# Position phase: alternating direction of the key-tile walk, with the key tile kept across query-quarter boundaries

A Trainium2 kernel in raw Bass, reviewed for correctness before it was run.

## The reference

~~~python
import numpy as np
import jax
import jax.numpy as jnp
def _softmax(x, axis=-1):
    return jax.nn.softmax(x, axis=axis)
def _gelu(x):
    return jax.nn.gelu(x, approximate=True)
def _silu(x):
    return jax.nn.silu(x)
def _sigmoid(x):
    return jax.nn.sigmoid(x)
def _layernorm(x, axis=-1, eps=1e-05):
    m = jnp.mean(x, axis=axis, keepdims=True)
    v = jnp.var(x, axis=axis, keepdims=True)
    return (x - m) / jnp.sqrt(v + eps)
def _scatter_add(tgt, idx, src, axis=0):
    return tgt.at[idx].add(src)
def _segment_sum(src, seg, n):
    return jax.ops.segment_sum(src, seg, n)
kernel_name = 'mk_seq_preln_d1_jaxref_r4_521079'
def setup_inputs(seed: int=0):
    np.random.seed(seed)
    _w = jnp.asarray
    def _L0_attn_setup():
        import jax, jax.numpy as jnp
        import numpy as np
        import math
        HIDDEN = 256
        HEADS = 16
        HEAD_DIM = HIDDEN // HEADS
        MAX_POS = 512
        BATCH = 2
        SEQ = 512
        key = jax.random.key(seed)
        ks = jax.random.split(key, 8)
        s = 0.02
        return {'hidden_states': jax.random.normal(ks[0], (BATCH, SEQ, HIDDEN), jnp.float32), 'Wq': jax.random.normal(ks[1], (HIDDEN, HIDDEN), jnp.float32) * s, 'bq': jnp.zeros((HIDDEN,), jnp.float32), 'Wk': jax.random.normal(ks[2], (HIDDEN, HIDDEN), jnp.float32) * s, 'bk': jnp.zeros((HIDDEN,), jnp.float32), 'Wv': jax.random.normal(ks[3], (HIDDEN, HIDDEN), jnp.float32) * s, 'bv': jnp.zeros((HIDDEN,), jnp.float32), 'dist_emb': jax.random.normal(ks[4], (2 * MAX_POS - 1, HEAD_DIM), jnp.float32) * s}
    _L0_attn_in = _L0_attn_setup()
    def _L0_ffn_setup():
        import jax, jax.numpy as jnp
        import numpy as np
        TOP_K = 2
        key = jax.random.key(seed)
        ks = jax.random.split(key, 7)
        B, L, D, H, E, S = (2, 512, 256, 128, 16, 512)
        s = lambda fan_in: (1.0 / np.sqrt(fan_in)).astype(np.float32)
        return {'x': jax.random.normal(ks[0], (B, L, D), jnp.float32), 'gate_w': jax.random.normal(ks[1], (E, D), jnp.float32) * s(D), 'w1': jax.random.normal(ks[2], (E, H, D), jnp.float32) * s(D), 'w2': jax.random.normal(ks[3], (E, D, H), jnp.float32) * s(H), 'sfc1': jax.random.normal(ks[4], (S, D), jnp.float32) * s(D), 'sfc2': jax.random.normal(ks[5], (S, D), jnp.float32) * s(D), 'sfc3': jax.random.normal(ks[6], (D, S), jnp.float32) * s(S)}
    _L0_ffn_in = _L0_ffn_setup()
    _d = {'L0_attn_hidden_states': _L0_attn_in['hidden_states'], 'L0_attn_Wq': _L0_attn_in['Wq'], 'L0_attn_bq': _L0_attn_in['bq'], 'L0_attn_Wk': _L0_attn_in['Wk'], 'L0_attn_bk': _L0_attn_in['bk'], 'L0_attn_Wv': _L0_attn_in['Wv'], 'L0_attn_bv': _L0_attn_in['bv'], 'L0_attn_dist_emb': _L0_attn_in['dist_emb'], 'L0_ffn_gate_w': _L0_ffn_in['gate_w'], 'L0_ffn_w1': _L0_ffn_in['w1'], 'L0_ffn_w2': _L0_ffn_in['w2'], 'L0_ffn_sfc1': _L0_ffn_in['sfc1'], 'L0_ffn_sfc2': _L0_ffn_in['sfc2'], 'L0_ffn_sfc3': _L0_ffn_in['sfc3']}
    _x0 = _d['L0_attn_hidden_states']
    _d['L0_attn_hidden_states'] = jax.random.normal(jax.random.fold_in(jax.random.key(seed), 1), (8, 1024, 256), dtype=_x0.dtype)
    del _x0
    return _d
def reference(L0_attn_hidden_states, L0_attn_Wq, L0_attn_bq, L0_attn_Wk, L0_attn_bk, L0_attn_Wv, L0_attn_bv, L0_attn_dist_emb, L0_ffn_gate_w, L0_ffn_w1, L0_ffn_w2, L0_ffn_sfc1, L0_ffn_sfc2, L0_ffn_sfc3):
    def _L0_attn_ref(hidden_states, Wq, bq, Wk, bk, Wv, bv, dist_emb):
        import jax, jax.numpy as jnp
        import numpy as np
        import math
        HIDDEN = 256
        HEADS = 16
        HEAD_DIM = HIDDEN // HEADS
        MAX_POS = 512
        BATCH = 2
        SEQ = 512
        B, S, H = hidden_states.shape
        q = (hidden_states @ Wq.T + bq).reshape(B, S, HEADS, HEAD_DIM)
        k = (hidden_states @ Wk.T + bk).reshape(B, S, HEADS, HEAD_DIM)
        v = (hidden_states @ Wv.T + bv).reshape(B, S, HEADS, HEAD_DIM)
        scores = jnp.einsum('bqhd,bkhd->bhqk', q, k) / math.sqrt(HEAD_DIM)
        pos_q = jnp.arange(S)
        distance = pos_q[:, None] - pos_q[None, :]
        pos_emb = dist_emb[MAX_POS - 1 + distance]
        scores = scores + jnp.einsum('bqhd,qkd->bhqk', q, pos_emb)
        scores = scores + jnp.einsum('bkhd,qkd->bhqk', k, pos_emb)
        probs = jax.nn.softmax(scores, axis=-1)
        ctx = jnp.einsum('bhqk,bkhd->bqhd', probs, v)
        return ctx.reshape(B, S, H)
    def _L0_ffn_ref(x, gate_w, w1, w2, sfc1, sfc2, sfc3):
        import jax, jax.numpy as jnp
        import numpy as np
        TOP_K = 2
        B, L, D = x.shape
        E = gate_w.shape[0]
        shared = jnp.einsum('bls,ds->bld', jax.nn.silu(jnp.einsum('bld,sd->bls', x, sfc1)) * jnp.einsum('bld,sd->bls', x, sfc2), sfc3)
        logits = jnp.einsum('bld,ed->ble', x, gate_w)
        top_w, top_idx = jax.lax.top_k(logits, TOP_K)
        top_w = jax.nn.softmax(top_w, axis=-1)
        xf = x.reshape(-1, D)
        T = xf.shape[0]
        idx = top_idx.reshape(T, TOP_K)
        wk = top_w.reshape(T, TOP_K)
        dispatch = jnp.zeros((T, E), xf.dtype).at[jnp.arange(T)[:, None], idx].add(wk)
        h = jax.nn.silu(jnp.einsum('td,ehd->teh', xf, w1))
        moe = jnp.einsum('teh,te,edh->td', h, dispatch, w2)
        return moe.reshape(B, L, D) + shared
    x = L0_attn_hidden_states
    x = x + _L0_attn_ref(_layernorm(x, axis=-1), L0_attn_Wq, L0_attn_bq, L0_attn_Wk, L0_attn_bk, L0_attn_Wv, L0_attn_bv, L0_attn_dist_emb)
    x = x + _L0_ffn_ref(_layernorm(x, axis=-1), L0_ffn_gate_w, L0_ffn_w1, L0_ffn_w2, L0_ffn_sfc1, L0_ffn_sfc2, L0_ffn_sfc3)
    return x
_drawn_inputs = setup_inputs
def setup_inputs(seed=0):
    import zlib
    import numpy as np
    out = dict(_drawn_inputs(seed))
    spreads = {'L0_attn_bq': (0.0, 0.8), 'L0_attn_bk': (0.0, 0.8), 'L0_attn_bv': (0.0, 0.1)}
    factors = {'L0_attn_Wq': 3.877, 'L0_attn_Wk': 3.768, 'L0_attn_dist_emb': 8.0}
    for name, (base, spread) in spreads.items():
        noise = np.random.default_rng([zlib.crc32(name.encode()), seed]).standard_normal(out[name].shape)
        drawn = base * np.exp(spread * noise) if base else spread * noise
        out[name] = jnp.asarray(drawn.astype(out[name].dtype))
    for name, factor in factors.items():
        out[name] = (out[name] * factor).astype(out[name].dtype)
    return out
~~~

## The kernel before

This version passed the check below.

Parts that the change does not touch are left out, as marked.

~~~python
from contextlib import ExitStack
import numpy as np
import concourse.bass as bass
from concourse import mybir
from concourse.alu_op_type import AluOpType as ALU
FP32 = mybir.dt.float32
BF16 = mybir.dt.bfloat16
U32 = mybir.dt.uint32
ACT = mybir.ActivationFunctionType
AXIS = mybir.AxisListType
P = 128
B, S, D = 8, 1024, 256
H, DH = 16, 16
BH = B * H
HG = H // 2
E, F = 16, 128
SH = 512
MAX_POS = 512
TABLE = 2 * S
EPS = 1e-5
DC = D // P
TOK = 512
TT = TOK // P
GROUPS = B * S // TOK
KT = S // P
PART_A = (0, 0, 0, 1, 1, 2)
PART_B = (0, 1, 2, 0, 1, 0)
ROWS = len(PART_A) * DH
HQ = 64
HK = HQ
ZQ = 256
WIN = HQ + P - 1
def wait_count(engine, semaphore, count):
    if not (isinstance(count, int) and count <= 0):
        engine.wait_ge(semaphore, count)
def wait_apart(engine, semaphore, count, passed):
# ... lines 37 to 39 left out
def all_groups(engine, group):
    group(0, 0, True)
    with engine.Fori(0, GROUPS // 2 - 1) as i:
        group(i * 2 + 1, 1, True)
        group(i * 2 + 2, 0, True)
    group(GROUPS - 1, 1, False)
def tokens_of(tensor, g):
    return tensor.rearrange("b (c t p) d -> (b c) p t d", c=S // TOK, p=P)[bass.ds(g, 1)].rearrange("o p t d -> (o p) t d")
def _bank_pair(ctx, nc, name):
    return ctx.enter_context(nc.psum_tensor(name, [P, 2, 512], FP32))
def project(nc, io, scratch):
    WIDE = 2 * DH * TABLE // P
    with ExitStack() as ctx:
        def sb(name, shape, dt=FP32):
            return ctx.enter_context(nc.sbuf_tensor(name, shape, dt))
        def sem(name):
            return ctx.enter_context(nc.semaphore(name))
# ... lines 57 to 75 left out
        psT = ctx.enter_context(nc.psum_tensor("p_psT", [P, DC, TOK], FP32))
        psQK = ctx.enter_context(nc.psum_tensor("psQK", [P, 4, TOK], FP32))
        psV = ctx.enter_context(nc.psum_tensor("psV", [P, TT, D], FP32))
# ... lines 79 to 88 left out
        STORES = 3 * 6 + 1
        with nc.Block() as block:
            @block.sync
            def _(sp):
# ... lines 93 to 117 left out
                for bias, name in ((bias_q, "bq"), (bias_k, "bk")):
                    with nc.allow_non_contiguous_dma(reason="256 biases, once"):
                        sp.dma_start(bias[:, :], io[name].rearrange("(c p) -> p c", p=P)).then_inc(weights_in, 16)
                sp.dma_start(bias_v[:, :], io["bv"].rearrange("(a n) -> a n", a=1).to_broadcast([P, D])).then_inc(weights_in, 16)
# ... lines 122 to 196 left out
                                            ALU.add).then_inc(v_ready, 1)
                    dve.wait_ge(part2, g + 1)
                    nc.vector.tensor_tensor(parts[:, par, 2].rearrange("p a t -> p (a t)"), rest[:, :],
                                            parts[:, par, 1].rearrange("p a t -> p (a t)"), ALU.subtract).then_inc(part3, 1)
                normalise(0, 0)
                dve.wait_ge(weights_in, 7 * 16)
                nc.vector.tensor_scalar(bias_k4[:, :], bias_k[:, :], -0.25, None, ALU.mult).then_inc(bias_set, 1)
                cut_tables()
                all_groups(dve, group)
            @block.tensor
            def _(pe):
                def transpose_x(g, par):
                    pe.wait_ge(xn_ready, g + 1)
                    for c in range(DC):
                        for t in range(TT):
                            ins = nc.tensor.transpose(psT[:, c, t * P:(t + 1) * P], xn[:, par, t, c * P:(c + 1) * P], ident[:, :])
                    ins.then_inc(xT_psum, 1)
                def group(g, par, more):
                    pe.wait_ge(xT_ready, g + 1)
                    wait_count(pe, qk32_ready, g * 4)
                    for slot in range(4):
                        w, half = (wq, wk)[slot // 2], slot % 2
                        for c in range(DC):
                            ins = nc.tensor.matmul(psQK[:, slot, :], w[:, c, half * P:(half + 1) * P], xT[:, par, c, :],
                                                   start=c == 0, stop=c == DC - 1)
                        ins.then_inc(qk_psum, 1)
                    if more:
                        transpose_x(g + 1, 1 - par)
                    wait_count(pe, v_ready, g)
                    for t in range(TT):
                        for c in range(DC):
                            ins = nc.tensor.matmul(psV[:, t, :], xT[:, par, c, t * P:(t + 1) * P], wv[:, c, :],
                                                   start=c == 0, stop=c == DC - 1)
                    ins.then_inc(v_psum, 1)
                pe.wait_ge(weights_in, 7 * 16)
                transpose_x(0, 0)
                all_groups(pe, group)
            @block.scalar
            def _(act):
                def copy_x(g, par):
                    act.wait_ge(xT_psum, g + 1)
                    nc.scalar.activation(xT[:, par], psT[:, :, :], ACT.Copy).then_inc(xT_ready, 1)
                def group(g, par, more):
                    wait_count(act, rest1, g)
                    for slot in range(4):
                        bias, scale = ((bias_q, 1.0), (bias_k4, -0.25))[slot // 2]
                        act.wait_ge(qk_psum, g * 4 + slot + 1)
                        nc.scalar.activation(qk32[:, slot * TOK:(slot + 1) * TOK], psQK[:, slot, :], ACT.Identity,
                                             bias=bias[:, slot % 2:slot % 2 + 1], scale=scale).then_inc(qk32_ready, 1)
                    if more:
                        copy_x(g + 1, 1 - par)
                    act.wait_ge(qk32_ready, g * 4 + 4)
                    wait_count(act, stored[par], g // 2 * STORES * 16)
                    nc.scalar.activation(parts[:, par, 0].rearrange("p a t -> p (a t)"), qk32[:, :], ACT.Copy).then_inc(part1, 1)
                    act.wait_ge(rest1, g + 1)
                    nc.scalar.activation(parts[:, par, 1].rearrange("p a t -> p (a t)"), rest[:, :], ACT.Copy).then_inc(part2, 1)
                act.wait_ge(weights_in, 7 * 16)
                act.wait_ge(bias_set, 1)
                copy_x(0, 0)
                all_groups(act, group)
def position(nc, scratch):
    PER_BLOCK = 4
    QQ = S // (HQ * PER_BLOCK)
    BLOCKS = QQ * KT
    STEPS = 8
    LEAD = 4
    ORDER = [("query", 0), ("query", 1)] + [("key", step) for step in range(LEAD)]
    for step in range(2, STEPS):
        ORDER += [("query", step)] + [("key", step + LEAD - 2)] * (step + LEAD - 2 < STEPS)
    QS, KS = HQ // STEPS, P // STEPS
    PARTS = 8
    PQ = HQ // PARTS
    GROUPS6 = len(PART_A)
    with ExitStack() as ctx:
        def sb(name, shape, dt=FP32):
            return ctx.enter_context(nc.sbuf_tensor(name, shape, dt))
        def sem(name):
            return ctx.enter_context(nc.semaphore(name))
        queries = [sb(f"queries{h}", [ROWS, BH, HQ], BF16) for h in range(PER_BLOCK)]
        keys = sb("keys", [ROWS, 2, BH, HK], BF16)
        falling = [sb(f"falling{i}", [ROWS, WIN], BF16) for i in range(2)]
        rising = [sb(f"rising{i}", [ROWS, WIN], BF16) for i in range(2)]
        z = [sb(f"z{i}", [P, HQ, P]) for i in range(2)]
        q_ps = [_bank_pair(ctx, nc, f"q_ps{i}") for i in range(2)]
        k_ps = [_bank_pair(ctx, nc, f"k_ps{i}") for i in range(2)]
        keys_in = [sem(f"keys_in{half}") for half in range(2)]
        queries_in = [sem(f"queries_in{h}") for h in range(PER_BLOCK)]
        falling_in = [sem(f"falling_in{i}") for i in range(2)]
        rising_in = [sem(f"rising_in{i}") for i in range(2)]
        z_out = [[sem(f"z_out{i}_{part}") for part in range(PARTS)] for i in range(2)]
        pe_passed, sp_passed = sem("z_pe_passed"), sem("z_sp_passed")
        q_terms, q_copied, k_terms, k_added = sem("q_terms"), sem("q_copied"), sem("k_terms"), sem("k_added")
        with nc.Block() as block:
            @block.sync
            def _(sp):
                def load_queries(qq, h):
                    for g in range(GROUPS6):
                        sp.dma_start(queries[h][g * DH:(g + 1) * DH, :, :].rearrange("d (g h) s -> d g (h s)", h=HG),
                                     scratch["q_tiles"][PART_A[g], qq * PER_BLOCK + h].rearrange("g d h s -> d g (h s)")
                                     ).then_inc(queries_in[h], 16)
                def load_keys(kt, half):
                    for g in range(GROUPS6):
                        sp.dma_start(keys[g * DH:(g + 1) * DH, half].rearrange("d (g h) s -> d g (h s)", h=HG),
                                     scratch["k_tiles"][PART_A[g], bass.ds(kt * 2 + half, 1)].rearrange("o g d h s -> d (o g) (h s)")
                                     ).then_inc(keys_in[half], 16)
                def load_falling(qq, kt, h):
                    sp.dma_start(falling[h % 2][:, :], scratch["tables"][0, :, bass.ds(kt * P + (S - HQ - (qq * PER_BLOCK + h) * HQ), WIN)]
                                 ).then_inc(falling_in[h % 2], 16)
                def load_rising(qq, kt, h):
                    sp.dma_start(rising[h % 2][:, :], scratch["tables"][1, :, bass.ds((S - P + (qq * PER_BLOCK + h) * HQ) - kt * P, WIN)]
                                 ).then_inc(rising_in[h % 2], 16)
                def block_of(qq, kt, nxt, last=False):
                    for h in range(PER_BLOCK):
                        m = (kt + qq * KT) * PER_BLOCK + h
                        if h == PER_BLOCK - 1 and not last:
                            for half in range(2):
                                wait_apart(sp, k_terms, m * STEPS + (half + 1) * STEPS // 2, sp_passed)
                                load_keys(nxt[1], half)
                        wait_apart(sp, k_added, (m + 1) * STEPS, sp_passed)
                        for part in range(PARTS):
                            first = qq * PER_BLOCK * HQ + h * HQ + part * PQ
                            sp.dma_start(scratch["z"][first // ZQ][:, first % ZQ:first % ZQ + PQ, bass.ds(kt * P, P)],
                                         z[h % 2][:, part * PQ:(part + 1) * PQ, :]).then_inc(z_out[h % 2][part], 16)
                        load_rising(*((qq, kt) if h < 2 else nxt), (h + 2) % PER_BLOCK)
                        wait_apart(sp, q_terms, (m + 2) * STEPS, sp_passed)
                        load_falling(*((qq, kt) if h < 1 else nxt), (h + 3) % PER_BLOCK)
                        if nxt[0] == qq + 1:
                            for j in ((0, 1), (2,), (3,), ())[h]:
                                load_queries(qq + 1, j)
                for h in range(2):
                    load_queries(0, h)
                    load_falling(0, 0, h)
                    load_rising(0, 0, h)
                for half in range(2):
                    load_keys(0, half)
                for h in range(2, PER_BLOCK):
                    load_queries(0, h)
                sp.wait_ge(q_terms, STEPS)
                load_falling(0, 0, 2)
                for qq in range(QQ):
                    with sp.Fori(0, KT - 1) as kt:
                        block_of(qq, kt, (qq, kt + 1))
                    block_of(qq, KT - 1, (qq + 1, 0) if qq < QQ - 1 else (0, 0), last=qq == QQ - 1)
                for i in range(2):
                    for part in range(PARTS):
                        sp.wait_ge(z_out[i][part], BLOCKS * PER_BLOCK // 2 * 16)
                    sp.wait_ge(falling_in[i], (BLOCKS * PER_BLOCK // 2 + 2 - i) * 16)
                    sp.wait_ge(rising_in[i], (BLOCKS * PER_BLOCK // 2 + 1) * 16)
            @block.tensor
            def _(pe):
                def query_terms(m, h, step):
                    wait_count(pe, q_copied, m * STEPS + step - 1)
                    for i in range(QS):
                        q = step * QS + i
                        ins = nc.tensor.matmul(q_ps[step % 2][:, i // 4, (i % 4) * P:(i % 4 + 1) * P], queries[h][:, :, q],
                                               falling[h % 2][:, HQ - 1 - q:HQ - 1 - q + P], start=True, stop=True)
                    ins.then_inc(q_terms, 1)
                def key_terms(m, h, step):
                    pe.wait_ge(k_added, m * STEPS + max(step - 1, 0))
                    for i in range(KS):
                        k = step * KS + i
                        ins = nc.tensor.matmul(k_ps[step % 2][:, i // 8, (i % 8) * HQ:(i % 8 + 1) * HQ], keys[:, k // HK, :, k % HK],
                                               rising[h % 2][:, P - 1 - k:P - 1 - k + HQ], start=True, stop=True)
                    ins.then_inc(k_terms, 1)
                pe.wait_ge(queries_in[0], GROUPS6 * 16)
                pe.wait_ge(falling_in[0], 16)
                for step in range(STEPS):
                    query_terms(0, 0, step)
                with pe.Fori(0, BLOCKS) as n:
                    for h in range(PER_BLOCK):
                        m = n * PER_BLOCK + h
                        pe.wait_ge(rising_in[h % 2], (n * 2 + h // 2 + 1) * 16)
                        pe.wait_ge(falling_in[(h + 1) % 2], (n * 2 + (h + 1) // 2 + 1) * 16)
                        quarter = n // KT if h < PER_BLOCK - 1 else ((n + 1) % BLOCKS) // KT
                        pe.wait_ge(queries_in[(h + 1) % PER_BLOCK], (quarter + 1) * GROUPS6 * 16)
                        for kind, step in ORDER:
                            if kind == "query":
                                query_terms(m + 1, (h + 1) % PER_BLOCK, step)
                            else:
                                if h == 0 and step % (STEPS // 2) == 0:
                                    pe.wait_ge(keys_in[step // (STEPS // 2)], (n + 1) * GROUPS6 * 16)
                                key_terms(m, h, step)
            @block.scalar
            def _(act):
                def copy(m, h, step):
                    act.wait_ge(q_terms, m * STEPS + step + 1)
                    nc.scalar.activation(z[h % 2][:, step * QS:(step + 1) * QS, :],
                                         q_ps[step % 2][:, :, :].rearrange("p a (q k) -> p (a q) k", k=P), ACT.Copy).then_inc(q_copied, 1)
                for step in range(STEPS):
                    copy(0, 0, step)
                with act.Fori(0, BLOCKS) as n:
                    for h in range(PER_BLOCK):
                        for step in range(STEPS):
                            if step % (STEPS // PARTS) == 0:
                                act.wait_ge(z_out[(h + 1) % 2][step // (STEPS // PARTS)], (n * 2 + (h + 1) // 2) * 16)
                            copy(n * PER_BLOCK + h + 1, (h + 1) % PER_BLOCK, step)
            @block.vector
            def _(dve):
                with dve.Fori(0, BLOCKS) as n:
                    for h in range(PER_BLOCK):
                        m = n * PER_BLOCK + h
                        dve.wait_ge(q_copied, (m + 1) * STEPS)
                        for step in range(STEPS):
                            dve.wait_ge(k_terms, m * STEPS + step + 1)
                            part = z[h % 2][:, :, step * KS:(step + 1) * KS].rearrange("p q k -> p k q")
                            nc.vector.tensor_tensor(part, k_ps[step % 2][:, :, :].rearrange("p a (k q) -> p (a k) q", q=HQ),
                                                    part, ALU.add).then_inc(k_added, 1)
def attend(nc, io, scratch, ctx_all):
    GT = 4
    VW = 32
    HALF = KT // 2
    ZSLOTS = 4
    ROW_DMAS = len(PART_A) + len(PART_B)
    with ExitStack() as ctx:
        def sb(name, shape, dt=FP32):
            return ctx.enter_context(nc.sbuf_tensor(name, shape, dt))
        def sem(name):
            return ctx.enter_context(nc.semaphore(name))
        ident = sb("a_ident", [P, P])
        q_rows = [sb(f"q_rows{i}", [ROWS, S], BF16) for i in range(2)]
        k_rows = [sb(f"k_rows{i}", [ROWS, S], BF16) for i in range(2)]
        z = [sb(f"a_z{i}", [P, S]) for i in range(ZSLOTS)]
        scores = [sb(f"scores{i}", [P, S]) for i in range(GT)]
        minus_max = sb("minus_max", [P, GT])
        probs = [sb(f"probs{i}", [P, S]) for i in range(2)]
        probs_t = [sb(f"probs_t{i}", [P, KT, GT * P]) for i in range(2)]
        v_batch = sb("v_batch", [P, 2, KT, H, DH])
        v_head = [sb(f"v_head{i}", [P, KT, VW]) for i in range(2)]
        pv_sb = sb("pv_sb", [P, P])
        inv_sum = sb("inv_sum", [P, GT])
        qk_ps = [_bank_pair(ctx, nc, f"qk_ps{i}") for i in range(2)]
        pt_ps = [ctx.enter_context(nc.psum_tensor(f"pt_ps{i}", [P, HALF, P], FP32)) for i in range(2)]
        pv_ps = ctx.enter_context(nc.psum_tensor("pv_ps", [P, 512], FP32))
        back_ps = ctx.enter_context(nc.psum_tensor("back_ps", [P, 512], FP32))
        ident_in, v_in, v_head_ready, v_head_set = sem("ident_in"), sem("v_in"), sem("v_head_ready"), sem("v_head_set")
        rows_in = [sem(f"rows_in{i}") for i in range(2)]
        z_in = [sem(f"z_in{i}") for i in range(ZSLOTS)]
        dve_passed, pool_passed = sem("a_dve_passed"), sem("a_pool_passed")
        qk_done, scores_ready, exp_done = sem("qk_done"), sem("scores_ready"), sem("exp_done")
        transposed = [sem(f"transposed{i}") for i in range(2)]
        copied = [sem(f"copied{i}") for i in range(2)]
        pv_done, pv_copied, back_done, inv_ready, ctx_written = (
            sem(n) for n in ("pv_done", "pv_copied", "back_done", "inv_ready", "ctx_written"))
        with nc.Block() as block:
            @block.sync
            def _(sp):
                def load_rows(h, slot, batch):
                    rows, name, pattern = ((q_rows, "q_rows", PART_A), (k_rows, "k_rows", PART_B))[batch // 2]
                    for g in range(batch % 2 * 3, batch % 2 * 3 + 3):
                        sp.dma_start(rows[slot][g * DH:(g + 1) * DH, :],
                                     scratch[name][pattern[g], bass.ds(h // HG, 1), :, bass.ds(h % HG, 1), :].rearrange("g d h s -> (g d) (h s)")
                                     ).then_inc(rows_in[slot], 16)
                def load_z(h, t):
                    sp.dma_start(z[t % ZSLOTS][:, :], scratch["z"][t * P // ZQ][bass.ds(h, 1), t * P % ZQ:t * P % ZQ + P, :].rearrange(
                        "o q k -> (o q) k")).then_inc(z_in[t % ZSLOTS], 16)
                def head(h, slot, last=False):
                    if not last:
                        wait_count(sp, qk_done, h * KT)
                    for t in range(KT):
                        if not last and t < 4:
                            load_rows(h + 1, 1 - slot, t)
                        if not (last and t >= KT - ZSLOTS):
                            sp.wait_ge(scores_ready, h * KT + t + 1)
                            load_z(h + (t + ZSLOTS) // KT, (t + ZSLOTS) % KT)
                sp.dma_start(ident[:, :], io["ident"]).then_inc(ident_in, 16)
                for t in range(ZSLOTS):
                    load_rows(0, 0, t)
                    load_z(0, t)
                head(0, 0)
                with sp.Fori(0, BH // 2 - 1) as i:
                    head(i * 2 + 1, 1)
                    head(i * 2 + 2, 0)
                head(BH - 1, 1, last=True)
            @block.gpsimd
            def _(pool):
                def load_v(b):
# ... lines 473 to 489 left out
                head_v(0, 0)
                with pool.Fori(1, H) as h:
                    head_v(0, h)
                with pool.Fori(1, B) as b:
                    load_v(b)
                    wait_apart(pool, v_in, b * 16 + 16, pool_passed)
                    with pool.Fori(0, H) as h:
                        head_v(b, h)
            @block.tensor
            def _(pe):
                def scores_of(h, t, slot):
                    n = h * KT + t
                    if t == 0:
                        pe.wait_ge(rows_in[slot], (h // 2 + 1) * ROW_DMAS * 16)
                    if isinstance(n, int) and n in (2, 3):
                        pe.wait_ge(scores_ready, n - 1)
                    for c in range(S // 512):
                        ins = nc.tensor.matmul(qk_ps[t % 2][:, c, :], q_rows[slot][:, t * P:(t + 1) * P],
                                               k_rows[slot][:, c * 512:(c + 1) * 512], start=True, stop=True)
                    ins.then_inc(qk_done, 1)
                def transpose_probs(h, t, back=None):
                    n = h * KT + t
                    if isinstance(n, int) and n == 0:
                        pe.wait_ge(exp_done, 1)
                    for half in range(2):
# ... lines 515 to 517 left out
                    for half in range(2):
                        for k in range(HALF):
                            kt = half * HALF + k
                            ins = nc.tensor.transpose(pt_ps[half][:, k, :], probs[t % 2][:, kt * P:(kt + 1) * P], ident[:, :])
                        ins.then_inc(transposed[half], 1)
                def products(g, slot, part):
                    if part == 0:
                        wait_count(pe, pv_copied, g)
                        pe.wait_ge(v_head_ready, g + 1)
                    for kt in range(part * 2, part * 2 + 2):
                        for j in range(GT):
                            ins = nc.tensor.matmul(pv_ps[j * VW:(j + 1) * VW, 0:P], v_head[slot][:, kt, :],
                                                   probs_t[slot][:, kt, j * P:(j + 1) * P], start=kt == 0, stop=kt == KT - 1)
                    if part == GT - 1:
                        ins.then_inc(pv_done, 1)
                def transpose_back(g):
                    nc.tensor.transpose(back_ps[:, 0:P], pv_sb[:, :], ident[:, :]).then_inc(back_done, 1)
                def head(h, slot, first=False, last=False):
                    for t in range(KT):
                        g = h * 2 + t // GT
                        if t < KT - 2:
                            scores_of(h, t + 2, slot)
                        elif not last:
                            scores_of(h + 1, t + 2 - KT, 1 - slot)
                        if t % GT == 0 and not first:
                            products(g - 2, t // GT, GT - 1)
                        elif t % GT > 0 and not (first and t < GT):
                            products(g - 1, 1 - t // GT, t % GT - 1)
                        transpose_probs(h, t, back=g - 2 if t % GT == 2 and not first else None)
                pe.wait_ge(ident_in, 16)
                scores_of(0, 0, 0)
                scores_of(0, 1, 0)
                head(0, 0, first=True)
                with pe.Fori(0, BH // 2 - 1) as i:
                    head(i * 2 + 1, 1)
                    head(i * 2 + 2, 0)
                head(BH - 1, 1, last=True)
                groups = BH * 2
                products(groups - 2, 0, GT - 1)
# ... lines 557 to 567 left out
            def _(act):
# ... lines 569 to 578 left out
                def copy_products(g):
                    act.wait_ge(pv_done, g + 1)
                    nc.scalar.activation(pv_sb[:, :], pv_ps[:, 0:P], ACT.Copy).then_inc(pv_copied, 1)
                def head(h, first=False):
                    for t in range(KT):
                        exponentials(h, t)
                        if t > 0:
                            copy_half(h, t - 1)
                        elif not first:
                            copy_half(h - 1, KT - 1)
                        if t % GT == 0 and not first:
                            copy_products(h * 2 + t // GT - 2)
                head(0, first=True)
                with act.Fori(0, BH // 2 - 1) as i:
                    head(i * 2 + 1)
                    head(i * 2 + 2)
# ... lines 595 to 600 left out
            def _(dve):
# ... lines 602 to 618 left out
                def normalise(h, g, half):
                    dve.wait_ge(inv_ready, g + 1)
                    out = ctx_all[:, bass.ds(h, 1), half * GT:(half + 1) * GT, :].rearrange("p o j d -> p (o j) d")
                    nc.vector.tensor_tensor(out, back[:, :, 0:DH], inv_sum[:, :, None].to_broadcast([P, GT, DH]), ALU.mult
                                            ).then_inc(ctx_written, 1)
                def head(h, first=False, last=False):
                    for t in range(KT):
                        if t < KT - 1:
                            add_positions(h, t + 1)
                        elif not last:
                            add_positions(h + 1, 0)
                        if t % GT == 3 and not first:
                            invert(h * 2 + t // GT - 2)
                        if t > 0:
                            copy_half(h, t - 1)
                        elif not first:
                            copy_half(h - 1, KT - 1)
                        if t % GT == 3 and not first:
                            normalise(h - 1, h * 2 + t // GT - 2, t // GT)
                add_positions(0, 0)
                head(0, first=True)
                with dve.Fori(0, BH // 2 - 1) as i:
                    head(i * 2 + 1)
                    head(i * 2 + 2)
                head(BH - 1, last=True)
                groups = BH * 2
                copy_half(BH - 1, KT - 1)
# ... lines 646 to 648 left out
def mix(nc, io, ctx_all):
    SU = SH // P
    UNITS = SU + E
    with ExitStack() as ctx:
        def sb(name, shape, dt=FP32):
            return ctx.enter_context(nc.sbuf_tensor(name, shape, dt))
        def sem(name):
            return ctx.enter_context(nc.semaphore(name))
# ... lines 657 to 691 left out
        psT = ctx.enter_context(nc.psum_tensor("m_psT", [P, DC, TOK], FP32))
        logits_ps = psT[:, 0, 0:TT * E].rearrange("p (t e) -> p t e", e=E)
        dispatch_ps = psT[0:3 * E, 1, 0:TOK // 2].bitcast(BF16)
        first_ps = [ctx.enter_context(nc.psum_tensor(f"first_ps{i}", [P, TOK], FP32)) for i in range(2)]
        second_ps = [ctx.enter_context(nc.psum_tensor(f"second_ps{i}", [P, TOK], FP32)) for i in range(2)]
        y_ps = ctx.enter_context(nc.psum_tensor("y_ps", [P, TT, D], FP32))
# ... lines 698 to 707 left out
        STAT_STEPS = 2 * TT
        GATE_STEPS = 12 + 2 * TT
# ... lines 710 to 713 left out
        ADD, STATS, AGGREGATE, NORM, TRANSPOSE, LOGITS, TOP, PLACE, GAP_EXP, WEIGHT, HIT, SPREAD, CUT, DISPATCH = (
            1, 2, 3, 4, 6, 8, 9, 10, 11, 12, 13, 14, 15, 17)
        with nc.Block() as block:
            @block.sync
            def _(sp):
# ... lines 719 to 728 left out
                for name, dst in gate_loads + loads:
                    src = io[name]
                    arrived = gate_in if (name, dst) in gate_loads else weights_in
                    if name in ("gate_t", "sfc1_t", "sfc2_t", "sfc3_t"):
                        src = src.rearrange("(c p) n -> p c n", p=P)
# ... lines 734 to 745 left out
            def _(pool):
                nc.gpsimd.memset(minus_half[:, :], -0.5).then_inc(consts_set, 1)
                pool.wait_ge(consts_set, 1)
                with pool.Fori(0, GROUPS) as g:
                    pool.wait_ge(var_ready, g + 1)
                    nc.gpsimd.tensor_tensor(rstd[:, :], var_eps[:, :], minus_half[:, :], ALU.pow).then_inc(rstd_ready, 1)
            @block.vector
            def _(dve):
# ... lines 754 to 834 left out
                def group(g, par, more):
                    for u in range(UNITS):
# ... lines 837 to 839 left out
                        nc.vector.tensor_tensor(hidden[u % 2][:, :], second_ps[u % 2][:, :], silu[u % 2][:, :], ALU.mult
                                                ).then_inc(hidden_ready, 1)
                        if u == 0 and not (isinstance(g, int) and g == 0):
                            output(g - 1, 1 - par)
                        if more:
# ... lines 845 to 851 left out
            def _(pe):
# ... lines 853 to 873 left out
                def unit_products(g, par, u):
                    wait_count(pe, hidden_ready, g * UNITS + u - 1)
                    for c in range(DC):
                        w = sfc1[:, c, u * P:(u + 1) * P] if u < SU else w1[:, c, u - SU, :]
                        nc.tensor.matmul(first_ps[u % 2][:, :], w, xT[par][:, c, :], start=c == 0, stop=c == DC - 1)
                    if u < SU:
                        for c in range(DC):
                            ins = nc.tensor.matmul(second_ps[u % 2][:, :], sfc2[:, c, u * P:(u + 1) * P], xT[par][:, c, :],
                                                   start=c == 0, stop=c == DC - 1)
                    else:
                        if u == SU:
                            pe.wait_ge(dispatch_ready, g + 1)
                        ins = nc.tensor.matmul(second_ps[u % 2][:, :], select[:, u - SU, :], dispatch_t[par][:, :], start=True, stop=True)
                    ins.then_inc(unit_in, 1)
                def unit_output(g, u):
                    pe.wait_ge(hidden_ready, g * UNITS + u + 1)
                    if u == 0:
                        wait_count(pe, y_ready, g)
                    w = sfc3[:, u, :] if u < SU else w2[:, u - SU, :]
                    for t in range(TT):
                        ins = nc.tensor.matmul(y_ps[:, t, :], hidden[u % 2][:, t * P:(t + 1) * P], w,
                                               start=u == 0 and t % 2 == 0, stop=u == UNITS - 1, skip_group_check=True)
                    ins.then_inc(unit_out, 1)
                def group(g, par, more):
                    for u in range(UNITS):
                        unit_products(g, par, u)
                        if u > 0:
                            unit_output(g, u - 1)
                        elif not (isinstance(g, int) and g == 0):
                            unit_output(g - 1, UNITS - 1)
                        if more:
# ... lines 905 to 934 left out
def build(nc, io, phases=("project", "position", "attend", "mix")):
    scratch = {
        "q_rows": nc.dram_tensor("q_rows_all", [3, BH // HG, DH, HG, S], BF16).ap(),
        "k_rows": nc.dram_tensor("k_rows_all", [3, BH // HG, DH, HG, S], BF16).ap(),
        "q_tiles": nc.dram_tensor("q_tiles_all", [3, S // HQ, BH // HG, DH, HG, HQ], BF16).ap(),
        "k_tiles": nc.dram_tensor("k_tiles_all", [3, S // HK, BH // HG, DH, HG, HK], BF16).ap(),
        "tables": nc.dram_tensor("tables", [2, ROWS, TABLE], BF16).ap(),
        "v": nc.dram_tensor("v_all", [B, P, KT, D], FP32).ap(),
        "z": [nc.dram_tensor(f"z_all{i}", [BH, ZQ + 1, S], FP32).ap() for i in range(S // ZQ)],
# ... lines 944 to 946 left out
    with nc.sbuf_tensor("ctx_all", [P, BH, KT, DH], FP32) as ctx_all:
        attend(nc, io, scratch, ctx_all)
        mix(nc, io, ctx_all)
def kernel(L0_attn_hidden_states, L0_attn_Wq, L0_attn_bq, L0_attn_Wk, L0_attn_bk, L0_attn_Wv, L0_attn_bv,
           L0_attn_dist_emb, L0_ffn_gate_w, L0_ffn_w1, L0_ffn_w2, L0_ffn_sfc1, L0_ffn_sfc2, L0_ffn_sfc3):
    import ml_dtypes
    import concourse.bacc as bacc
    from concourse.bass_utils import run_bass_kernel_spmd
    select = np.zeros((3, E, E, P), ml_dtypes.bfloat16)
# ... lines 956 to 958 left out
    def width_first(a):
        a = np.asarray(a)
        return np.swapaxes(a.reshape(*a.shape[:-1], 2, HG, DH), -1, -2).reshape(a.shape)
    arrays = {
        "x": L0_attn_hidden_states, "bq": width_first(L0_attn_bq), "bk": width_first(L0_attn_bk), "bv": L0_attn_bv,
# ... lines 964 to 971 left out
    }
    nc = bacc.Bacc("TRN2", target_bir_lowering=False, num_devices=1)
    io, in_map = {}, {}
    for name, a in arrays.items():
        a = np.ascontiguousarray(a)
        in_map[f"in_{name}"] = a
        io[name] = nc.dram_tensor(f"in_{name}", a.shape, mybir.dt.from_np(a.dtype), kind="ExternalInput").ap()
    io["out"] = nc.dram_tensor("out_x", [B, S, D], FP32, kind="ExternalOutput").ap()
    build(nc, io)
    return run_bass_kernel_spmd(nc, [in_map], core_ids=[0]).results[0]["out_x"]
~~~

## The change

The position phase walks four query quarters over eight key tiles, and each quarter used to begin again at key tile 0. The new version walks the tiles forwards in even quarters and backwards in odd ones, so the last tile of one quarter is the first of the next and its keys stay in SBUF. This saves three loads of the `keys` buffer. The loop index `j` now counts blocks, `key_tile` maps it to the tile, and the tensor engine's wait on `keys_in` drops one load per finished quarter.

~~~diff
--- before.py
+++ after.py
@@ -288,8 +288,10 @@
         q_terms, q_copied, k_terms, k_added = sem("q_terms"), sem("q_copied"), sem("k_terms"), sem("k_added")
         with nc.Block() as block:
             @block.sync
             def _(sp):
+                def key_tile(qq, j):
+                    return j if qq % 2 == 0 else KT - 1 - j
                 def load_queries(qq, h):
                     for g in range(GROUPS6):
                         sp.dma_start(queries[h][g * DH:(g + 1) * DH, :, :].rearrange("d (g h) s -> d g (h s)", h=HG),
                                      scratch["q_tiles"][PART_A[g], qq * PER_BLOCK + h].rearrange("g d h s -> d g (h s)")
@@ -304,11 +306,11 @@
                                  ).then_inc(falling_in[h % 2], 16)
                 def load_rising(qq, kt, h):
                     sp.dma_start(rising[h % 2][:, :], scratch["tables"][1, :, bass.ds((S - P + (qq * PER_BLOCK + h) * HQ) - kt * P, WIN)]
                                  ).then_inc(rising_in[h % 2], 16)
-                def block_of(qq, kt, nxt, last=False):
+                def block_of(qq, j, kt, nxt, last=False):
                     for h in range(PER_BLOCK):
-                        m = (kt + qq * KT) * PER_BLOCK + h
+                        m = (j + qq * KT) * PER_BLOCK + h
                         if h == PER_BLOCK - 1 and not last:
                             for half in range(2):
                                 wait_apart(sp, k_terms, m * STEPS + (half + 1) * STEPS // 2, sp_passed)
                                 load_keys(nxt[1], half)
@@ -319,9 +321,9 @@
                                          z[h % 2][:, part * PQ:(part + 1) * PQ, :]).then_inc(z_out[h % 2][part], 16)
                         load_rising(*((qq, kt) if h < 2 else nxt), (h + 2) % PER_BLOCK)
                         wait_apart(sp, q_terms, (m + 2) * STEPS, sp_passed)
                         load_falling(*((qq, kt) if h < 1 else nxt), (h + 3) % PER_BLOCK)
-                        if nxt[0] == qq + 1:
+                        if last and qq < QQ - 1:
                             for j in ((0, 1), (2,), (3,), ())[h]:
                                 load_queries(qq + 1, j)
                 for h in range(2):
                     load_queries(0, h)
@@ -333,11 +335,11 @@
                     load_queries(0, h)
                 sp.wait_ge(q_terms, STEPS)
                 load_falling(0, 0, 2)
                 for qq in range(QQ):
-                    with sp.Fori(0, KT - 1) as kt:
-                        block_of(qq, kt, (qq, kt + 1))
-                    block_of(qq, KT - 1, (qq + 1, 0) if qq < QQ - 1 else (0, 0), last=qq == QQ - 1)
+                    with sp.Fori(0, KT - 1) as j:
+                        block_of(qq, j, key_tile(qq, j), (qq, key_tile(qq, j + 1)))
+                    block_of(qq, KT - 1, key_tile(qq, KT - 1), ((qq + 1) % QQ, key_tile(qq, KT - 1)), last=True)
                 for i in range(2):
                     for part in range(PARTS):
                         sp.wait_ge(z_out[i][part], BLOCKS * PER_BLOCK // 2 * 16)
                     sp.wait_ge(falling_in[i], (BLOCKS * PER_BLOCK // 2 + 2 - i) * 16)
@@ -373,9 +375,9 @@
                             if kind == "query":
                                 query_terms(m + 1, (h + 1) % PER_BLOCK, step)
                             else:
                                 if h == 0 and step % (STEPS // 2) == 0:
-                                    pe.wait_ge(keys_in[step // (STEPS // 2)], (n + 1) * GROUPS6 * 16)
+                                    pe.wait_ge(keys_in[step // (STEPS // 2)], (n + 1 - n // KT) * GROUPS6 * 16)
                                 key_terms(m, h, step)
             @block.scalar
             def _(act):
                 def copy(m, h, step):
~~~

## The check

The check is the build for the chip, then a run in the instruction-level simulator with its race detector on. The run must end, and the outputs must be finite and agree with the reference within bounds. The ways it can end:

A. it passes
B. a data race: two accesses to the same memory (SBUF, PSUM or DRAM) that nothing orders, a PSUM bank conflict among them
C. a semaphore race: a wait that different increments can meet, or an increment or clear that is not ordered with a wait and can change what the wait sees
D. deadlock or hang: instructions wait on each other for ever, whether the build finds the cycle, the simulator stops, or the run times out
E. NaN or inf turns up in an output or on the way
F. wrong values: finite, but they differ from the reference by more than the check allows
G. a read of memory that was never written or still holds another tile's data, or an access out of bounds
H. the build refuses the kernel: no space, an operand or instruction that the hardware rules do not allow, or a check of the builder such as low-precision accumulation
I. the chip stops the program with an error

## The review, before the run

**Sizes.** QQ = 4, KT = 8, BLOCKS = 32, PER_BLOCK = 4, STEPS = 8. Block n = qq·8 + j.

**Key order, safe.** Quarter 0 ends on tile 7 and `key_tile(1, 0)` is 7. Quarter 1 ends on 0 and quarter 2 starts on 0. Quarter 2 ends on 7, as quarter 3 starts. The final `nxt` is tile 0 of quarter 0, as before.

**Register expressions, safe.** `KT - 1 - j` with j in 0..6 gives 1..7, and `key_tile(qq, j + 1)` gives 0..6. The slices of `tables`, `k_tiles` and `z` stay in bounds. An integer minus a register value was already used in `load_rising`.

**keys_in counts, safe.** One load precedes the loop, and each non-last block adds one. Block n therefore needs n + 1 - n // 8 loads, which is the new wait. At n = 8 that is 8 loads, and 1 + 7 were issued.

**Key reuse, safe.** `load_keys` runs only in non-last blocks, behind `k_terms` with a correct `m`. Skipping it in a last block leaves the right tile in place.

**Inside the Fori, safe.** With `last=False` the query-loading branch is not emitted, so `j` keeps the loop register.

**Last block of quarters 0, 1 and 2: least trust.** `block_of` now takes a parameter `j`, and each pass over `h` computes `m = (j + qq * KT) * PER_BLOCK + h`. At the end of the same pass stands `for j in ((0, 1), (2,), (3,), ())[h]:`. That loop rebinds the parameter. Previously `m` used `kt`, so the inner name was harmless.

For qq = 0 with j = 7 passed in:
- h = 0: m = 28, right. SP waits for `k_added` 232 and `q_terms` 240. The inner loop leaves j = 1.
- h = 1: m = 5 instead of 29. The `k_added` wait is 48 instead of 240; the `q_terms` wait is 56 instead of 248. j becomes 2.
- h = 2: m = 10 instead of 30. The waits are 88 and 96 instead of 248 and 256. j becomes 3.
- h = 3: m = 15 instead of 31. The waits are 128 and 136 instead of 256 and 264.

Every wait from h = 1 on was met long ago, so SP runs through three tiles at once.

**What then loses its order:**
- `z[1]`: SP issues the eight stores of tile 29 at once. `q_terms` 240 implies only that ACT's copies 0 to 5 of that tile are done, through `wait_count(pe, q_copied, m * STEPS + step - 1)`. Parts 6 and 7 are unordered against ACT's writes. All eight parts are unordered against DVE's in-place `tensor_tensor(part, ..., part, ALU.add)`, which has barely started.
- `z[0]`: the h = 2 stores likewise precede that tile's copies and adds.
- `rising[1]`: `load_rising` at h = 1 overwrites the table that `key_terms` for tile 29 still reads.
- `falling[0]` and `queries[2]`: both are reloaded while `query_terms` for tile 30 reads them.

**Secondary effects.** Two stores can now be in flight on one `z_out[0][part]`, and two loads on one `rising_in[1]`. The DMA page of the Trainium skill warns that in-flight DMAs sharing a semaphore can satisfy a wait with mixed increments. That would be a semaphore race. The early `z[1]` stores come first in SP's program order, so the data conflict should appear first.

**Hang, unlikely.** The number of increments is unchanged, and the next call receives a fresh `j`. Quarter 3 skips the branch, so its final waits are correct.

**Build and numerics.** No new shapes or dtypes. Without a race detector, `scratch["z"]` would hold stale or partial position scores for those tiles, giving wrong values.

Chances: A 3%, B 78%, C 12%, D 1%, E 1%, F 3%, G 1%, H 1%, I 0%.

Forecast: B

## The result

The version failed with a data race.

~~~text
RaceCondition: Single-core race (core 0)
READ(z1) without proper synchronization with prior op WRITE(z1) which is DVE instruction #500, but this READ is only synchronized with DVE instructions through #499. The current op is SDMA packets on HWDGE queue of SP (qSPDynamicHW) engines 0,1,2,3,4,5,6,7,8,9,10,11,12,13,14,15 (#773 on engine 0).
Prior Instruction I-3731 : DVE TensorTensor wait:S[k_terms]>=R[DVE_tmp_3728] out=[dt.float32@z1_set:[[8192, 128], [1, 16], [128, 64]]] in=[dt.float32@k_ps0_set:[[1024, 128], [1, 1024]], dt.float32@z1_set:[[8192, 128], [1, 16], [128, 64]]] op=AluOpType.add  update:S[k_added]++1
Current Instruction I-1187 :  SP DMACopy wait:S[k_added]>=48 out=[dt.float32@z_all0_set+66432:[[263168, 128], [1024, 8], [1, 128]]] in=[dt.float32@z1_set:[[8192, 128], [128, 8], [1, 128]]] queue=qSPDynamicHW mode=Copy oob_is_err=True cce_op=AluOpType.bypass single_packet=False ant_dge_precooked=True  update:S[z_out1_0]+=16
~~~

## The repair

A later version passed the same check. Against the failing version:

~~~diff
--- before.py
+++ after.py
@@ -317,20 +317,20 @@
                         wait_apart(sp, k_added, (m + 1) * STEPS, sp_passed)
                         for part in range(PARTS):
                             first = qq * PER_BLOCK * HQ + h * HQ + part * PQ
                             sp.dma_start(scratch["z"][first // ZQ][:, first % ZQ:first % ZQ + PQ, bass.ds(kt * P, P)],
                                          z[h % 2][:, part * PQ:(part + 1) * PQ, :]).then_inc(z_out[h % 2][part], 16)
                         load_rising(*((qq, kt) if h < 2 else nxt), (h + 2) % PER_BLOCK)
                         wait_apart(sp, q_terms, (m + 2) * STEPS, sp_passed)
                         load_falling(*((qq, kt) if h < 1 else nxt), (h + 3) % PER_BLOCK)
                         if last and qq < QQ - 1:
-                            for j in ((0, 1), (2,), (3,), ())[h]:
-                                load_queries(qq + 1, j)
+                            for used in ((0, 1), (2,), (3,), ())[h]:
+                                load_queries(qq + 1, used)
                 for h in range(2):
                     load_queries(0, h)
                     load_falling(0, 0, h)
                     load_rising(0, 0, h)
                 for half in range(2):
                     load_keys(0, half)
                 for h in range(2, PER_BLOCK):
                     load_queries(0, h)
                 sp.wait_ge(q_terms, STEPS)
@@ -370,19 +370,19 @@
                         pe.wait_ge(rising_in[h % 2], (n * 2 + h // 2 + 1) * 16)
                         pe.wait_ge(falling_in[(h + 1) % 2], (n * 2 + (h + 1) // 2 + 1) * 16)
                         quarter = n // KT if h < PER_BLOCK - 1 else ((n + 1) % BLOCKS) // KT
                         pe.wait_ge(queries_in[(h + 1) % PER_BLOCK], (quarter + 1) * GROUPS6 * 16)
                         for kind, step in ORDER:
                             if kind == "query":
                                 query_terms(m + 1, (h + 1) % PER_BLOCK, step)
                             else:
                                 if h == 0 and step % (STEPS // 2) == 0:
-                                    pe.wait_ge(keys_in[step // (STEPS // 2)], (n + 1 - n // KT) * GROUPS6 * 16)
+                                    pe.wait_ge(keys_in[step // (STEPS // 2)], (n // KT * (KT - 1) + n % KT + 1) * GROUPS6 * 16)
                                 key_terms(m, h, step)
             @block.scalar
             def _(act):
                 def copy(m, h, step):
                     act.wait_ge(q_terms, m * STEPS + step + 1)
                     nc.scalar.activation(z[h % 2][:, step * QS:(step + 1) * QS, :],
                                          q_ps[step % 2][:, :, :].rearrange("p a (q k) -> p (a q) k", k=P), ACT.Copy).then_inc(q_copied, 1)
                 for step in range(STEPS):
                     copy(0, 0, step)
~~~

## Which parts matter

Each of these was run through the same check:

- only the part of the repair at lines 379 to 379 (from `pe.wait_ge(keys_in[step // (STEPS // 2)], (n + 1 - n // KT) * GROUPS6 `) of the failing version: failed with a data race, as before

## Why

`block_of(qq, j, kt, nxt, last=False)` takes the block index as its parameter `j` and recomputes `m = (j + qq * KT) * PER_BLOCK + h` on every pass over `h`. At the end of the same pass, in the last block of quarters 0, 1 and 2, stands `for j in ((0, 1), (2,), (3,), ())[h]:`. In Python that loop assigns the function's own `j`. The old code used the same inner name harmlessly, because `m` was then built from `kt`.

Take quarter 0, called with j = KT - 1 = 7:

- h = 0: m = 28. SP waits for `k_added` 232 and `q_terms` 240, both right. The inner loop leaves j = 1.
- h = 1: m = (1 + 0) * 4 + 1 = 5 instead of 29. The wait before the stores is (5 + 1) * 8 = 48 instead of 240.
- h = 2: m = 10, wait 88 instead of 248.
- h = 3: m = 15, wait 128 instead of 256.

SP has already seen 232, so the wait for 48 holds nothing back. It issues the stores of `z[1]` with nothing to hold them behind the adds into that buffer.

The tool message fits this in the fields checked here. The DMA carries `wait:S[k_added]>=48`. Its destination offset is 66432 = 64 * 1024 + 7 * 128, which is query row 64 (qq = 0, h = 1, part 0) and key tile 7. It updates `z_out1_0`.

The prior write is a DVE add into `z1` at offset 0 that reads `k_ps0`, so it is step 0 of a `z[1]` tile. The correct wait at h = 0 covers adds up to tile 28's last one, and the next DVE add is tile 29's step 0. That agrees with "only synchronized with DVE instructions through #499" and a conflict at #500.

The first hunk of the repair renames the inner variable to `used`. Then `j` stays 7 and m runs 28, 29, 30, 31. The `k_added` waits become 232, 240, 248, 256 and the `q_terms` waits 240, 248, 256, 264. This restores the missing order for the `z` stores and for the reloads of `rising`, `falling` and `queries`, so it is a cure and not a way to silence the detector.

The second hunk rewrites the `keys_in` wait. With n = KT * q + r, the old form `n + 1 - n // KT` is KT*q + r + 1 - q. The new form `n // KT * (KT - 1) + n % KT + 1` is q*(KT - 1) + r + 1. They are equal for every n. The run with this hunk alone failed with a data race, as before, so it does not remove the fault.

The rename alone was not run. By the arithmetic above it should be enough, but the evidence does not settle whether the second hunk serves some other purpose, such as how the register expression is lowered. The body of `wait_apart` is left out. The number of DVE instructions before this phase was not counted, so #500 is tied to tile 29 by its access pattern and its place after the wait for 232, not by an absolute count. The races that would follow for h = 2 and h = 3, and in quarters 1 and 2, were never reached (not run).

## On a chip

Yes, it could do harm: the wait for 48 is long satisfied, so the DMA may store `z[1]` before the vector engine has added the key terms, and the attention phase would read incomplete position scores; how often would depend on timing, and no chip run is shown. This rests on the code and on the Trainium skill's page "Trainium Architecture — The Big Picture", which says that engines run in parallel, are ordered only by semaphores, and that unsynchronised access to the same memory is a real hazard.

## The review in hindsight

The review was right. The deciding step was to follow `j` as a Python name through a whole pass of `block_of` in the last block, where "That loop rebinds the parameter", rather than to read `m`'s formula once. It then worked out the waits per `h` with numbers, and its 48 for h = 1 is the count in the tool message.

It also named `z[1]` and DVE's in-place add among the conflicts. It argued that this would be met before the possible semaphore races on `z_out[0][part]` and `rising_in[1]`, since the `z[1]` stores come first in SP's order, and the run bore that out.

It cleared the new `keys_in` count as correct. The algebra above agrees with this: the repair's form of the count is equal for every n. The partial run that changed only that line shows no more than that the line does not remove the fault. No real flaw in the review shows.

## What to carry to other kernels

When a change gives a function a new parameter or derives a count from a different variable, search the rest of the body for loops that assign the same name, and recompute the count after each pass. A name that was harmless before can become wrong the moment a wait depends on it. A wait whose target is too low does not itself hang; it can pass too early, so put real numbers on each wait in the special last trip and compare each with the count that the data needs. A target that falls below an earlier one on the same semaphore, as 48 after 232 here, can be a sign of a fault, so compare it with the count that the data needs; but targets that rise can still be too low.
